# A change to a kernel

A Trainium2 kernel in Tile for eight cores. Each change is traced through the code before it is run; then its result is given, and at the end why.

## The inputs

From the reference program:

~~~python
kernel_name = 'mk_xattn_seq_d1_seqx_r2_4e2fd5'
_drawn_inputs = setup_float32
def setup_float32(seed: int=0):
    np.random.seed(seed)
    _w = jnp.asarray
    def _rec_inputs():
        import jax
        import jax.numpy as jnp
        _rk = jax.random.key(0)
        x = 7.22e-05 + 1 * jax.random.normal(jax.random.fold_in(_rk, 1), (32, 512, 512), jnp.float32)
        _lenS = 512 - jax.random.randint(jax.random.fold_in(_rk, 7), (32,), 0, max(1, 512 // 4) + 1, jnp.int32)
        _lenS2 = 512 - jax.random.randint(jax.random.fold_in(_rk, 8), (32,), 0, max(1, 512 // 4) + 1, jnp.int32)
        _ctx_1024P = jax.random.normal(jax.random.fold_in(_rk, 11), (32, 16, 512), jnp.float32)
        _ctx_1024c = jax.random.dirichlet(jax.random.fold_in(_rk, 511), 0.3 * jnp.ones((16,), jnp.float32), (32, 512))
        _ctx_1024t = jnp.einsum('bsk,bkd->bsd', _ctx_1024c, _ctx_1024P)
        _ctx_1024t = _ctx_1024t * jax.lax.rsqrt(jnp.mean(jnp.square(_ctx_1024t)) + 1e-12) * 0.953939
        ctx_1024 = 4.13588e-05 + 0.999923 * (_ctx_1024t + 0.3 * jax.random.normal(jax.random.fold_in(_rk, 611), (32, 512, 512), jnp.float32))
        return (x, ctx_1024)
    x, ctx_1024 = _rec_inputs()
    def _L0_xattn_setup():
        import jax, jax.numpy as jnp
        import numpy as np
        NH = 16
        key = jax.random.key(0)
        ks = jax.random.split(key, 5)
        B, N, D = (4, 1024, 512)
        return {'tgt': jax.random.normal(ks[0], (B, N, D), dtype=jnp.float32), 'memory': jax.random.normal(ks[1], (B, N, D), dtype=jnp.float32), 'Wq': jax.random.normal(ks[2], (D, D), dtype=jnp.float32) * (1.0 / np.sqrt(D)), 'Wk': jax.random.normal(ks[3], (D, D), dtype=jnp.float32) * (1.0 / np.sqrt(D)), 'Wv': jax.random.normal(ks[4], (D, D), dtype=jnp.float32) * (1.0 / np.sqrt(D))}
    _L0_xattn_all = _L0_xattn_setup()
    _L0_xattn_in = {k: v for k, v in _L0_xattn_all.items() if k in ('Wq', 'Wk', 'Wv')}
    del _L0_xattn_all
    return {'x': x, 'ctx_1024': ctx_1024, 'L0_xattn_Wq': _L0_xattn_in['Wq'], 'L0_xattn_Wk': _L0_xattn_in['Wk'], 'L0_xattn_Wv': _L0_xattn_in['Wv']}
def setup_float32(seed=0):
    import zlib
    import numpy as np
    out = dict(_drawn_inputs(seed))
    spreads = {}
    factors = {}
    for name, (base, spread) in spreads.items():
        noise = np.random.default_rng([zlib.crc32(name.encode()), seed]).standard_normal(out[name].shape)
        drawn = base * np.exp(spread * noise) if base else spread * noise
        out[name] = jnp.asarray(drawn.astype(out[name].dtype))
    for name, factor in factors.items():
        out[name] = (out[name] * factor).astype(out[name].dtype)
    return out
def setup_inputs():
    return {k: jnp.asarray(v).astype(jnp.bfloat16) for k, v in setup_float32(0).items()}
~~~

## The kernel

This version passes the check below.

~~~python
import math
from concourse import bass, mybir
from concourse.libnrt import (
    PhysicalAddress,
    get_dma_mask_from_physical,
    logical_to_physical_core_id,
)
from concourse.masks import make_identity
BF = mybir.dt.bfloat16
F32 = mybir.dt.float32
ACTF = mybir.ActivationFunctionType
ALU = mybir.AluOpType
AX = mybir.AxisListType
P = 128
D = 512
NT = 8
ROWS = 64
SCALE = 1.0 / math.sqrt(32.0)
GROUPS = ((1, 2), (4, 6), (2, 4), (6, 8))
STAGES = ((0,), (1, 2), (3, 4), (5, 6), (7,))
NS = len(STAGES)
NG = len(GROUPS)
NSEM_DST = 4 + NG * (NS - 1)
NX = 4
LATE = (NS - 2, NS - 1)
def input_shard_spec():
    shard = (("core_a", "core_b", "hbm"), None)
    return {"L0_xattn_Wq": shard, "L0_xattn_Wk": shard, "L0_xattn_Wv": shard}
def kernel(tc, ins, outs):
    nc = tc.nc
    x, ctx = ins["x"], ins["ctx_1024"]
    wq, wk, wv = ins["L0_xattn_Wq"], ins["L0_xattn_Wk"], ins["L0_xattn_Wv"]
    out = outs[0]
    with (
        tc.tile_pool(name="sb", bufs=1) as sb,
        tc.tile_pool(name="work", bufs=2) as work,
        tc.tile_pool(name="ps_tp", bufs=3, space=bass.MemoryType.PSUM) as ps_tp,
        tc.tile_pool(name="ps_s", bufs=2, space=bass.MemoryType.PSUM) as ps_s,
        tc.tile_pool(name="ps_k", bufs=1, space=bass.MemoryType.PSUM) as ps_k,
        tc.tile_pool(name="ps_sm", bufs=2, space=bass.MemoryType.PSUM) as ps_sm,
    ):
        ident = sb.tile([P, P], BF, name="ident")
        zeros = sb.tile([P, D], BF, name="zeros")
        wq3 = sb.tile([32, 2, D], BF, name="wq3")
        wk3 = sb.tile([32, 2, D], BF, name="wk3")
        wv3 = sb.tile([32, 2, D], BF, name="wv3")
        ctxs = sb.tile([P, 4, D], BF, name="ctxs")
        x0s = sb.tile([P, 4, D], BF, name="x0s")
        wkT = sb.tile([P, 4, 64], BF, name="wkT")
        wqT = sb.tile([P, 4, 64], BF, name="wqT")
        wvT = sb.tile([P, 4, 64], BF, name="wvT")
        ctxT = [sb.tile([P, 4, P], BF, name=f"ctxT{kb}") for kb in range(4)]
        kTa = sb.tile([64, 3, P], BF, name="kTa")
        kTb = sb.tile([64, P], BF, name="kTb")
        qbd = [sb.tile([64, 2, ROWS], BF, name=f"qbd{t}") for t in range(NT)]
        hmask = sb.tile([64, 2], F32, name="hmask")
        vaug = sb.tile([P, 4, 65], BF, name="vaug")
        warm = sb.tile([P, 1], F32, name="warm")
        xa = sb.tile([P, D], BF, name="xa")
        xe = sb.tile([P, NX, D], BF, name="xe")
        dst_r1 = sb.tile([P, D], BF, name="dst_r1")
        dst_e1 = [sb.tile([P, NX // 2, D], BF, name=f"dst_e1_{i}") for i in range(2)]
        dst_far = sb.tile([P, 6, D], BF, name="dst_far")
        xs, dst = [None], [None]
        att_all = [sb.tile([ROWS if s == NS - 1 else P, 8, 64], BF, name=f"att_all{s}") for s in range(NS)]
        for s in range(1, NS):
            rows = ROWS * len(STAGES[s])
            xs.append(sb.tile([rows, 8 if s in LATE else 4, D], BF, name=f"xs{s}"))
            dst.append([
                sb.tile([rows, hi - (0 if s in LATE and g == 0 else lo), 4 * D], BF, name=f"dst{s}_{g}")
                for g, (lo, hi) in enumerate(GROUPS)
            ])
        shared = [a[:] for a in att_all] + [d[:] for per in dst[1:] for d in per]
        shared += [dst_r1[:], dst_e1[0][:], dst_e1[1][:], dst_far[:]]
        with (
            tc.manual_schedule(),
            tc.collective(
                replica_groups=[list(range(8))], shared_outs=shared, sems=NS + NSEM_DST + 1
            ) as cc,
        ):
            sem_att = cc.sems[:NS]
            sem_r1, sem_e1a, sem_e1b, sem_far = cc.sems[NS : NS + 4]
            sem_dst = [None] + [cc.sems[NS + 4 + NG * s : NS + 4 + NG * (s + 1)] for s in range(NS - 1)]
            sem_loc = cc.sems[NS + NSEM_DST]
            loc = {"bc": 0, "src": []}
            for kb in range(4):
                nc.sync.dma_start(out=ctxs[:, kb], in_=ctx[0, kb * P : (kb + 1) * P])
            nc.sync.dma_start(out=x0s[:, 0], in_=x[0, 0:P])
            for w3, w in ((wk3, wk), (wq3, wq), (wv3, wv)):
                nc.sync.dma_start(out=w3[:], in_=w[:, :].rearrange("(a p) d -> p a d", p=32))
            nc.sync.dma_start(out=x0s[:, 1:4], in_=x[0, P:512].rearrange("(a p) d -> p a d", p=P))
            make_identity(nc, ident[:])
            nc.vector.memset(zeros[:], 0.0)
            nc.vector.memset(warm[:], 0.0)
            nc.scalar.activation(warm[:], warm[:], ACTF.Exp)
            nc.vector.memset(vaug[:, :, 64:65], 1.0)
            nc.vector.memset(hmask[:], 0.0)
            nc.vector.memset(hmask[0:32, 0:1], SCALE)
            nc.vector.memset(hmask[32:64, 1:2], SCALE)
            for s in LATE:
                nc.gpsimd.memset(xs[s][:], 0.0)
            pid = nc.sync.partition_id()
            pid_p = nc.gpsimd.partition_id()
            def load(s):
                r0 = ROWS * STAGES[s][0]
                nc.sync.dma_start(out=xs[s][:], in_=x[bass.ds(4 * pid, 4), r0 : r0 + P].rearrange("b p d -> p b d"))
            load(1)
            nc.sync.dma_start(out=xa[:], in_=x[bass.ds(2 * pid, 2), 0:ROWS])
            for d in range(2):
                nc.sync.dma_start(
                    out=xe[64 * d : 64 * d + 64],
                    in_=x[bass.ds(16 + 8 * (pid & 1) + NX * d, NX), 0:ROWS].rearrange("b p d -> p b d"),
                )
            load(2)
            def load_late(s):
                r0 = ROWS * STAGES[s][0]
                rows = ROWS * len(STAGES[s])
                nc.vector.memset(xs[s][:, 0, 0:1], 0.0)
                nc.vector.memset(xs[s][:, 4, 0:1], 0.0)
                nc.sync.dma_start(
                    out=xs[s][:, 4:8], cond=(pid != 0),
                    in_=x[bass.ds(4 * pid, 4), r0 : r0 + rows].rearrange("b p d -> p b d"),
                )
                nc.sync.dma_start(
                    out=xs[s][:, 0:4], cond=(pid == 1),
                    in_=x[0:4, r0 : r0 + rows].rearrange("b p d -> p b d"),
                )
            def dummies(n):
                ps = ps_s.tile([P, D], F32, name="s", tag="s")
                for _ in range(n):
                    nc.tensor.matmul(ps[:], lhsT=zeros[:, 0:P], rhs=zeros[:], start=True, stop=True)
            def w_tr(src, dst_, copy):
                ps = ps_tp.tile([P, 4, P], BF, name="tps", tag="tps")
                for a in range(2):
                    for c in range(4):
                        nc.tensor.transpose(
                            ps[:, c, 32 * a : 32 * a + 32], src[:, a, c * P : (c + 1) * P], ident[0:32, 0:32]
                        )
                copy(dst_[:], ps[:, :, 0:64])
            def tr(src):
                ps = ps_tp.tile([P, 4, P], BF, name="tps", tag="tps")
                for c in range(4):
                    nc.tensor.transpose(ps[:, c], src[:, c * P : (c + 1) * P], ident[:])
                return ps
            def x_tr(qb, copy):
                ps = tr(x0s[:, qb])
                x0T = work.tile([P, 4, P], BF, name="x0T", tag="x0T")
                copy(x0T[:], ps[:])
                return x0T
            def q_proj(qb, x0T):
                ps = ps_sm.tile([P, 4, 64], F32, name="qps", tag="sm")
                q = ps[0:64, 0:2]
                for c in range(4):
                    nc.tensor.matmul(q, lhsT=wqT[:, c], rhs=x0T[:, c], start=(c == 0), stop=(c == 3))
                def split(i):
                    nc.vector.tensor_mul(
                        qbd[2 * qb + i][:],
                        ps[0:64, i : i + 1].to_broadcast([64, 2, ROWS]),
                        hmask[:].unsqueeze(2).to_broadcast([64, 2, ROWS]),
                    )
                return (lambda: split(0)), (lambda: split(1))
            def k_proj(ps, kb):
                for c in range(4):
                    nc.tensor.matmul(ps, lhsT=wkT[:, c], rhs=ctxT[kb][:, c], start=(c == 0), stop=(c == 3))
            def softmax(s):
                nm = work.tile([P, 1], F32, name="nm", tag="nm")
                nc.vector.tensor_reduce(nm[:], s[:], axis=AX.X, op=ALU.max, negate=True)
                p = work.tile([P, D], BF, name="p", tag="p")
                nc.scalar.activation(p[:], s[:], ACTF.Exp, bias=nm[:], scale=1.0)
                return p
            def scores(t):
                s = ps_s.tile([P, D], F32, name="s", tag="s")
                q = qbd[t][:].rearrange("p h q -> p (h q)")
                nc.tensor.matmul(s[:, 0 : 3 * P], lhsT=q, rhs=kTa[:].rearrange("p a b -> p (a b)"), start=True, stop=True)
                nc.tensor.matmul(s[:, 3 * P : 4 * P], lhsT=q, rhs=kTb[:], start=True, stop=True)
                return s
            def p_tr(p, copy):
                ps = ps_tp.tile([P, 4, P], BF, name="tps", tag="tps")
                for kc in range(4):
                    nc.tensor.transpose(ps[:, kc], p[:, kc * P : (kc + 1) * P], ident[:])
                pt = work.tile([P, 4, P], BF, name="pt", tag="pt")
                copy(pt[:], ps[:])
                return pt
            def pv_mm(pt):
                pv = ps_sm.tile([P, 4, 64], F32, name="pv", tag="sm")
                pv = pv[:].rearrange("p a b -> p (a b)")
                for kc in range(4):
                    nc.tensor.matmul(pv[:, 0:65], lhsT=pt[:, kc], rhs=vaug[:, kc], start=(kc == 0), stop=(kc == 3))
                return pv
            def norm(s, slot, pv):
                att = sb.tile([P, 64], BF, name=f"att{s}_{slot}")
                rec = work.tile([P, 1], F32, name="rec", tag="rec")
                nc.vector.reciprocal(rec[:], pv[:, 64:65])
                nc.vector.tensor_scalar_mul(att[:], pv[:, 0:64], rec[:, 0:1])
                return att
            def bcast(s, slot, att):
                inc = 0
                for h in range(2):
                    for d in range(2) if s == 0 else (slot,):
                        inc += cc.remote_dma_broadcast_einops(
                            att_all[s][64 * d : 64 * d + 64, :, 32 * h : 32 * h + 32],
                            att[64 * h : 64 * h + 64, 32 * h : 32 * h + 32],
                            remote_sem=sem_att[s], repeat="R p f -> S p R f", local_sem=sem_loc,
                        )
                        loc["bc"] += nc.gpsimd.remote_dma_broadcast_local_sem_inc
                loc["src"].append(att[:])
                return inc
            def acquire_att(s, inc):
                cc.wait_inc(sem_att[s], inc, acquire=[att_all[s][:]])
            def add_to(s, t):
                a = att_all[s][:].rearrange("p r f -> p (r f)")
                if len(t.shape) == 3:
                    a = a.unsqueeze(1).to_broadcast([t.shape[0], t.shape[1], D])
                nc.vector.tensor_add(t, t, a)
            def add(s):
                for j in range(0, xs[s].shape[1], 2):
                    add_to(s, xs[s][:, j : j + 2])
            def switch(body):
                for arm in tc.SwitchCoreId([mybir.EngineType.Pool], n=128):
                    lg = arm.logical
                    r = lg % 8
                    phys = lambda q: logical_to_physical_core_id(
                        lg - r + q, arm.node_id_4, trn_type="TRN2"
                    )
                    mask = lambda q: get_dma_mask_from_physical(phys(q), phys(0))
                    count = lambda lo, hi: sum(bin(mask(q)).count("1") for q in range(lo, hi))
                    def put(dst_, src, sem):
                        pa = PhysicalAddress.from_phys(phys(0))
                        cc.remote_dma(
                            dst_, src, remote_sem=sem, local_sem=sem_loc,
                            pid=pa.pnc, routing_id=pa.rid, dma_engine_mask=mask(r),
                        )
                    body(r, count, put)
            def send0(r, count, put):
                if r == 0:
                    cc.wait_inc(sem_r1, count(1, 2), acquire=[dst_r1[:]])
                    cc.wait_inc(sem_far, count(2, 8), acquire=[dst_far[:]])
                elif r == 1:
                    put(dst_r1[:], xa[:], sem_r1)
                else:
                    put(dst_far[:, r - 2], xa[:], sem_far)
            def send0e(i):
                sem = (sem_e1a, sem_e1b)[i]
                def body(r, count, put):
                    if r == 0:
                        cc.wait_inc(sem, count(1, 2), acquire=[dst_e1[i][:]])
                    elif r == 1:
                        put(
                            dst_e1[i][:].rearrange("p j d -> p (j d)"),
                            xe[:, 2 * i : 2 * i + 2].rearrange("p j d -> p (j d)"), sem,
                        )
                return body
            def send(s, last=False):
                def body(r, count, put):
                    if r == 0:
                        for g, (lo, hi) in enumerate(GROUPS):
                            cc.wait_inc(sem_dst[s][g], count(lo, hi), acquire=[dst[s][g][:]])
                    else:
                        g = [i for i, (lo, hi) in enumerate(GROUPS) if lo <= r < hi][0]
                        src = xs[s][:] if s not in LATE or r == 1 else xs[s][:, 4:8]
                        to = dst[s][g][:] if s in LATE and r == 1 else dst[s][g][:, r - GROUPS[g][0]]
                        if s in LATE and r == 1:
                            to = to.rearrange("p r f -> p (r f)")
                        put(to, src.rearrange("p j d -> p (j d)"), sem_dst[s][g])
                    if last:
                        n_local, srcs = loc["bc"], list(loc["src"])
                        if r:
                            n_local += count(r, r + 1) * (NS + 2 * (r == 1))
                            srcs += [xa[:]] + [t[:] for t in xs[1:]] + ([xe[:]] if r == 1 else [])
                        cc.wait_inc(sem_loc, n_local, acquire_for_writing=srcs, block_collective=True)
                switch(body)
            def put_out(dst_, src, pool=False):
                if pool:
                    nc.gpsimd.dma_start(out=dst_, in_=src, cond=(pid_p == 0))
                else:
                    nc.sync.dma_start(out=dst_, in_=src, cond=(pid == 0))
            def store(s, g):
                r0 = ROWS * STAGES[s][0]
                rows = ROWS * len(STAGES[s])
                lo, hi = (0, 1) if g < 0 else GROUPS[g]
                if s in LATE and g == 0:
                    lo = 0
                src = xs[s][:] if g < 0 else dst[s][g][:].rearrange("p r (j d) -> p (r j) d", j=4)
                put_out(out[4 * lo : 4 * hi, r0 : r0 + rows].rearrange("b p d -> p b d"), src)
            def store_xe(j, pool=False):
                put_out(out[16 + j : 24 : NX, 0:ROWS], xe[:, j], pool)
            def store_e1(j, pool=False):
                put_out(out[24 + j : 32 : NX, 0:ROWS], dst_e1[j // 2][:, j % 2], pool)
            def store0_far(d):
                put_out(out[4 + d : 16 : 2, 0:ROWS].rearrange("b p d -> p b d"), dst_far[64 * d : 64 * d + 64])
            V, A = nc.vector.tensor_copy, nc.scalar.copy
            dummies(4)
            for kb in range(4):
                V(ctxT[kb][:], tr(ctxs[:, kb])[:])
            x0T = x_tr(0, V)
            w_tr(wk3, wkT, A)
            w_tr(wq3, wqT, V)
            kpa = ps_k.tile([64, 3, P], F32, name="kpa")
            kpb = ps_sm.tile([P, 4, 64], F32, name="kpb", tag="sm")
            kpb = kpb[0:64, 0:2]
            k_proj(kpa[:, 0], 0)
            k_proj(kpa[:, 1], 1)
            q0, q1 = q_proj(0, x0T)
            k_proj(kpa[:, 2], 2)
            k_proj(kpb, 3)
            q0()
            A(kTa[:], kpa[:])
            V(kTb[:].rearrange("p (a b) -> p a b", a=2), kpb)
            w_tr(wv3, wvT, A)
            probs = {}
            sc0 = scores(0)
            q1()
            sc1 = scores(1)
            probs[0] = softmax(sc0)
            probs[1] = softmax(sc1)
            vps = ps_sm.tile([P, 4, 64], F32, name="vps", tag="sm")
            for kb in range(4):
                for c in range(4):
                    nc.tensor.matmul(
                        vps[:, kb], lhsT=ctxT[kb][:, c], rhs=wvT[:, c], start=(c == 0), stop=(c == 3)
                    )
            A(vaug[:, :, 0:64], vps[:])
            x0T = x_tr(1, V)
            pt0 = p_tr(probs.pop(0), V)
            q2, q3 = q_proj(1, x0T)
            q2()
            pv0 = pv_mm(pt0)
            pt1 = p_tr(probs.pop(1), A)
            sc2 = scores(2)
            acquire_att(0, bcast(0, 0, norm(0, 0, pv0)))
            q3()
            probs[2] = softmax(sc2)
            pv1 = pv_mm(pt1)
            add_to(0, xa[:])
            switch(send0)
            put_out(out[0:2, 0:ROWS], xa[:], True)
            for j in range(2):
                add_to(0, xe[:, j])
            store_xe(0, True)
            store_xe(1)
            switch(send0e(0))
            add_to(0, xe[:, 2:4])
            att1 = norm(1, 0, pv1)
            pv2 = pv_mm(p_tr(probs.pop(2), A))
            att2 = norm(1, 1, pv2)
            store_xe(2, True)
            acquire_att(1, bcast(1, 0, att1) + bcast(1, 1, att2))
            store_xe(3)
            switch(send0e(1))
            put_out(out[2:4, 0:ROWS], dst_r1[:])
            add(1)
            send(1)
            store_e1(0, True)
            store_e1(1)
            store_e1(2, True)
            store_e1(3)
            for d in range(2):
                store0_far(d)
            store(1, -1)
            store(1, 0)
            load_late(3)
            def prepare(qb):
                for f in q_proj(qb, x_tr(qb, A)):
                    f()
            def attend(s):
                inc = 0
                for t in STAGES[s]:
                    if t not in probs:
                        probs[t] = softmax(scores(t))
                for slot, t in enumerate(STAGES[s]):
                    inc += bcast(s, slot, norm(s, slot, pv_mm(p_tr(probs.pop(t), A))))
                acquire_att(s, inc)
            prepare(2)
            attend(2)
            prepare(3)
            attend(3)
            attend(4)
            load_late(4)
            add(2)
            send(2)
            store(1, 1)
            store(2, -1)
            store(2, 0)
            store(1, 2)
            store(1, 3)
            store(2, 1)
            add(3)
            send(3)
            store(3, 0)
            store(2, 2)
            store(2, 3)
            store(3, 1)
            add(4)
            send(4, True)
            store(4, 0)
            store(3, 2)
            store(3, 3)
            store(4, 1)
            store(4, 2)
            store(4, 3)
~~~

## The check

Each version is built for the chip and then run in the instruction-level simulator with its race detector on. The run must end, and the outputs must be finite and agree with the reference within bounds. A version can fail by a data race, a semaphore race, a deadlock, NaN or inf, wrong values, a read of memory that it has not written, or a refusal by the build. The simulator fills memory that was never written with NaN and refuses most reads of bytes that still belong to an earlier tile. Tile gives a tile its slot at its first write; tiles of one tag take their slots in the order in which the code first writes them, while other ready work may be reordered; a deadlock over slots is found when the kernel is built. The race detector takes semaphore waits and drains, with what follows from them, as order. Queue order serves between TensorE's matmuls and transposes, except in the row-tile case below; on another engine it does not order a compute instruction's write after an earlier compute instruction's read, whatever the distance. It also counts as data races, when nothing orders them, two engines on one PSUM bank and 32-partition quadrant, reads included; two matmuls from different row tiles of one tiling mode into one bank and quadrant; and two Pool instructions in which different Q7 cores both read or both write the same 16 partitions, the cores being counted from each operand's start partition. A wait on an engine's compute instruction covers its earlier compute instructions. Most reads of SBUF or PSUM bytes last written under another tensor's name are refused, padding included.

## Change 1, to the kernel above

~~~diff
--- before.py
+++ after.py
@@ -50,11 +50,10 @@
         wqT = sb.tile([P, 4, 64], BF, name="wqT")
         wvT = sb.tile([P, 4, 64], BF, name="wvT")
         ctxT = [sb.tile([P, 4, P], BF, name=f"ctxT{kb}") for kb in range(4)]
-        kTa = sb.tile([64, 3, P], BF, name="kTa")
-        kTb = sb.tile([64, P], BF, name="kTb")
+        kT = [sb.tile([64, n, P], BF, name=f"kT{i}") for i, n in enumerate((2, 1, 1))]
         qbd = [sb.tile([64, 2, ROWS], BF, name=f"qbd{t}") for t in range(NT)]
         hmask = sb.tile([64, 2], F32, name="hmask")
-        vaug = sb.tile([P, 4, 65], BF, name="vaug")
+        vs = sb.tile([P, 4, 64], BF, name="vs")
         warm = sb.tile([P, 1], F32, name="warm")
         xa = sb.tile([P, D], BF, name="xa")
         xe = sb.tile([P, NX, D], BF, name="xe")
@@ -93,7 +92,6 @@
             nc.vector.memset(zeros[:], 0.0)
             nc.vector.memset(warm[:], 0.0)
             nc.scalar.activation(warm[:], warm[:], ACTF.Exp)
-            nc.vector.memset(vaug[:, :, 64:65], 1.0)
             nc.vector.memset(hmask[:], 0.0)
             nc.vector.memset(hmask[0:32, 0:1], SCALE)
             nc.vector.memset(hmask[32:64, 1:2], SCALE)
@@ -147,6 +145,23 @@
                 x0T = work.tile([P, 4, P], BF, name="x0T", tag="x0T")
                 copy(x0T[:], ps[:])
                 return x0T
+            def x_tr_half(i, copy):
+                ps = ps_tp.tile([P, 4, P], BF, name="tps", tag="tps")
+                half = slice(64 * i, 64 * i + 64)
+                for c in range(4):
+                    nc.tensor.transpose(ps[:, c, 0:64], x0s[half, 0, c * P : (c + 1) * P], ident[half, half])
+                x0T = sb.tile([P, 4, ROWS], BF, name=f"x0Th{i}")
+                copy(x0T[:], ps[:, :, 0:64])
+                return x0T
+            def q_half(t, x0T):
+                ps = ps_sm.tile([P, 4, 64], F32, name="qps", tag="sm")
+                for c in range(4):
+                    nc.tensor.matmul(ps[0:64, 0], lhsT=wqT[:, c], rhs=x0T[:, c], start=(c == 0), stop=(c == 3))
+                nc.vector.tensor_mul(
+                    qbd[t][:],
+                    ps[0:64, 0:1].to_broadcast([64, 2, ROWS]),
+                    hmask[:].unsqueeze(2).to_broadcast([64, 2, ROWS]),
+                )
             def q_proj(qb, x0T):
                 ps = ps_sm.tile([P, 4, 64], F32, name="qps", tag="sm")
                 q = ps[0:64, 0:2]
@@ -162,36 +177,44 @@
             def k_proj(ps, kb):
                 for c in range(4):
                     nc.tensor.matmul(ps, lhsT=wkT[:, c], rhs=ctxT[kb][:, c], start=(c == 0), stop=(c == 3))
-            def softmax(s):
+            def softmax(t, s):
                 nm = work.tile([P, 1], F32, name="nm", tag="nm")
                 nc.vector.tensor_reduce(nm[:], s[:], axis=AX.X, op=ALU.max, negate=True)
                 p = work.tile([P, D], BF, name="p", tag="p")
-                nc.scalar.activation(p[:], s[:], ACTF.Exp, bias=nm[:], scale=1.0)
-                return p
+                den = work.tile([P, 1], F32, name="den", tag="den")
+                nc.scalar.activation(p[:], s[:], ACTF.Exp, bias=nm[:], scale=1.0, accum_out=den[:])
+                probs[t] = p, den
             def scores(t):
                 s = ps_s.tile([P, D], F32, name="s", tag="s")
                 q = qbd[t][:].rearrange("p h q -> p (h q)")
-                nc.tensor.matmul(s[:, 0 : 3 * P], lhsT=q, rhs=kTa[:].rearrange("p a b -> p (a b)"), start=True, stop=True)
-                nc.tensor.matmul(s[:, 3 * P : 4 * P], lhsT=q, rhs=kTb[:], start=True, stop=True)
+                k0 = 0
+                for k in kT:
+                    n = k.shape[1] * P
+                    nc.tensor.matmul(
+                        s[:, k0 : k0 + n], lhsT=q, rhs=k[:].rearrange("p a b -> p (a b)"), start=True, stop=True
+                    )
+                    k0 += n
                 return s
-            def p_tr(p, copy):
+            def p_tr(t, copy):
+                p, den = probs.pop(t)
                 ps = ps_tp.tile([P, 4, P], BF, name="tps", tag="tps")
                 for kc in range(4):
                     nc.tensor.transpose(ps[:, kc], p[:, kc * P : (kc + 1) * P], ident[:])
                 pt = work.tile([P, 4, P], BF, name="pt", tag="pt")
                 copy(pt[:], ps[:])
-                return pt
-            def pv_mm(pt):
+                rec = work.tile([P, 1], F32, name="rec", tag="rec", bufs=3)
+                nc.vector.reciprocal(rec[:], den[:])
+                return pt, rec
+            def pv_mm(pt_rec):
+                pt, rec = pt_rec
                 pv = ps_sm.tile([P, 4, 64], F32, name="pv", tag="sm")
-                pv = pv[:].rearrange("p a b -> p (a b)")
                 for kc in range(4):
-                    nc.tensor.matmul(pv[:, 0:65], lhsT=pt[:, kc], rhs=vaug[:, kc], start=(kc == 0), stop=(kc == 3))
-                return pv
-            def norm(s, slot, pv):
+                    nc.tensor.matmul(pv[:, 0], lhsT=pt[:, kc], rhs=vs[:, kc], start=(kc == 0), stop=(kc == 3))
+                return pv, rec
+            def norm(s, slot, pv_rec):
+                pv, rec = pv_rec
                 att = sb.tile([P, 64], BF, name=f"att{s}_{slot}")
-                rec = work.tile([P, 1], F32, name="rec", tag="rec")
-                nc.vector.reciprocal(rec[:], pv[:, 64:65])
-                nc.vector.tensor_scalar_mul(att[:], pv[:, 0:64], rec[:, 0:1])
+                nc.vector.tensor_scalar_mul(att[:], pv[:, 0], rec[:, 0:1])
                 return att
             def bcast(s, slot, att):
                 inc = 0
@@ -289,64 +312,70 @@
             def store0_far(d):
                 put_out(out[4 + d : 16 : 2, 0:ROWS].rearrange("b p d -> p b d"), dst_far[64 * d : 64 * d + 64])
             V, A = nc.vector.tensor_copy, nc.scalar.copy
+            probs = {}
             dummies(4)
             for kb in range(4):
                 V(ctxT[kb][:], tr(ctxs[:, kb])[:])
-            x0T = x_tr(0, V)
             w_tr(wk3, wkT, A)
+            x0T = x_tr_half(0, V)
             w_tr(wq3, wqT, V)
-            kpa = ps_k.tile([64, 3, P], F32, name="kpa")
-            kpb = ps_sm.tile([P, 4, 64], F32, name="kpb", tag="sm")
-            kpb = kpb[0:64, 0:2]
-            k_proj(kpa[:, 0], 0)
-            k_proj(kpa[:, 1], 1)
-            q0, q1 = q_proj(0, x0T)
-            k_proj(kpa[:, 2], 2)
-            k_proj(kpb, 3)
-            q0()
-            A(kTa[:], kpa[:])
-            V(kTb[:].rearrange("p (a b) -> p a b", a=2), kpb)
+            kps = [ps_k.tile([64, k.shape[1], P], F32, name=f"kps{i}") for i, k in enumerate(kT)]
+            k_proj(kps[0][:, 0], 0)
+            k_proj(kps[0][:, 1], 1)
+            A(kT[0][:], kps[0][:])
+            q_half(0, x0T)
+            k_proj(kps[1][:, 0], 2)
+            A(kT[1][:], kps[1][:])
+            k_proj(kps[2][:, 0], 3)
+            V(kT[2][:], kps[2][:])
             w_tr(wv3, wvT, A)
-            probs = {}
             sc0 = scores(0)
-            q1()
-            sc1 = scores(1)
-            probs[0] = softmax(sc0)
-            probs[1] = softmax(sc1)
+            softmax(0, sc0)
+            x0T = x_tr_half(1, V)
             vps = ps_sm.tile([P, 4, 64], F32, name="vps", tag="sm")
             for kb in range(4):
                 for c in range(4):
                     nc.tensor.matmul(
                         vps[:, kb], lhsT=ctxT[kb][:, c], rhs=wvT[:, c], start=(c == 0), stop=(c == 3)
                     )
-            A(vaug[:, :, 0:64], vps[:])
-            x0T = x_tr(1, V)
-            pt0 = p_tr(probs.pop(0), V)
+            q_half(1, x0T)
+            sc1 = scores(1)
+            pt0 = p_tr(0, V)
+            A(vs[:], vps[:])
+            x0T = x_tr(1, A)
+            pv0 = pv_mm(pt0)
             q2, q3 = q_proj(1, x0T)
+            acquire_att(0, bcast(0, 0, norm(0, 0, pv0)))
+            softmax(1, sc1)
             q2()
-            pv0 = pv_mm(pt0)
-            pt1 = p_tr(probs.pop(1), A)
             sc2 = scores(2)
-            acquire_att(0, bcast(0, 0, norm(0, 0, pv0)))
-            q3()
-            probs[2] = softmax(sc2)
-            pv1 = pv_mm(pt1)
             add_to(0, xa[:])
             switch(send0)
-            put_out(out[0:2, 0:ROWS], xa[:], True)
+            put_out(out[0:2, 0:ROWS], xa[:])
+            softmax(2, sc2)
             for j in range(2):
                 add_to(0, xe[:, j])
             store_xe(0, True)
             store_xe(1)
             switch(send0e(0))
+            q3()
             add_to(0, xe[:, 2:4])
-            att1 = norm(1, 0, pv1)
-            pv2 = pv_mm(p_tr(probs.pop(2), A))
-            att2 = norm(1, 1, pv2)
+            att1 = norm(1, 0, pv_mm(p_tr(1, A)))
+            att2 = norm(1, 1, pv_mm(p_tr(2, A)))
             store_xe(2, True)
             acquire_att(1, bcast(1, 0, att1) + bcast(1, 1, att2))
             store_xe(3)
             switch(send0e(1))
+            x2 = x_tr(2, A)
+            q4, q5 = q_proj(2, x2)
+            q4()
+            q5()
+            sc3 = scores(3)
+            softmax(3, sc3)
+            x3 = x_tr(3, A)
+            q6, q7 = q_proj(3, x3)
+            q6()
+            q7()
             put_out(out[2:4, 0:ROWS], dst_r1[:])
             add(1)
             send(1)
@@ -359,23 +388,13 @@
             store(1, -1)
             store(1, 0)
             load_late(3)
-            def prepare(qb):
-                for f in q_proj(qb, x_tr(qb, A)):
-                    f()
-            def attend(s):
+            for s in range(2, NS):
                 inc = 0
-                for t in STAGES[s]:
-                    if t not in probs:
-                        probs[t] = softmax(scores(t))
                 for slot, t in enumerate(STAGES[s]):
-                    inc += bcast(s, slot, norm(s, slot, pv_mm(p_tr(probs.pop(t), A))))
+                    if t + 1 < NT:
+                        softmax(t + 1, scores(t + 1))
+                    inc += bcast(s, slot, norm(s, slot, pv_mm(p_tr(t, A))))
                 acquire_att(s, inc)
-            prepare(2)
-            attend(2)
-            prepare(3)
-            attend(3)
-            attend(4)
-            load_late(4)
             add(2)
             send(2)
             store(1, 1)
@@ -384,10 +403,11 @@
             store(1, 2)
             store(1, 3)
             store(2, 1)
+            load_late(4)
             add(3)
             send(3)
+            store(2, 2)
             store(3, 0)
-            store(2, 2)
             store(2, 3)
             store(3, 1)
             add(4)
~~~

### Trace

**Step 1. The diff by hunk.**
- Tiles: `kTa`/`kTb` become the list `kT` of `[64,2,P]`, `[64,1,P]`, `[64,1,P]`. `vaug` (65 columns) becomes `vs` (64 columns), and the memset of its ones column goes.
- New helpers `x_tr_half` (tag `tps`, SBUF tiles `x0Th0`/`x0Th1`) and `q_half` (tag `sm`).
- `softmax` now fills `probs[t]` with `p` and `den`, the latter from `accum_out`. `scores` runs three matmuls. `p_tr` takes the reciprocal into `rec` with `bufs=3`. `pv_mm` and `norm` lose column 64.
- Main sequence: `kpa` (pool `ps_k`) and `kpb` (tag `sm`) become `kps0..2`, all from `ps_k`. Softmaxes, projections and copies move, and one `put_out` moves to the sync queue.
- Tail: a loop over stages 2 to 4 replaces `attend`. `load_late(4)` moves later, and two stores swap.

**Step 2. Softmax sum.** Does `den` equal what the ones column gave? `nc.scalar.activation(..., accum_out=den[:])` adds the fp32 Exp results along the free dim, 512 keys per row. The old sum used bf16 p, so the difference is rounding only. The Trainium skill's ScalarE activation tables page states that the accumulator output adds fp32 results along the free dim. `den` is [P,1] fp32 in SBUF, written before `reciprocal(rec, den)`, a dependency Tile tracks. Values hold.

**Step 3. Live `p`, `den`, `rec`.** Two slots each for `p` and `den`. Writing order is softmax 0, p_tr 0, softmax 1, softmax 2, p_tr 1, p_tr 2, softmax 3. Softmax 2 takes slot 0 of `p`, whose last reader is p_tr(0), already issued. Softmax 3 takes slot 1 after p_tr(1). In the tail, trip s=2 runs softmax(4), p_tr(3), softmax(5), p_tr(4); the last trip has t=7 and skips softmax(8). At most two are live. `rec` has three slots, and each is read by the next `norm`. No cycle.

**Step 4. Tag `sm`, two slots.** First writes run: qps(0), vps, qps(half 1), pv0, qps(1), pv1, pv2. `vps` takes the second slot, and qps(half 1) takes the first after `tensor_mul`. pv0 needs `vps` released, and `A(vs[:], vps[:])` precedes `pv_mm(pt0)`. qps(1) needs the half-1 projection's read, which has gone by. pv1 needs pv0's `norm`, already issued. pv2 needs `q2` and `q3`, both earlier in the code. Later, qps(2) and qps(3) are drained at once by q4..q7. The chain always releases before it demands.

**Step 5. Tag `s`, two slots.** dummies, sc0, sc1, sc2, sc3, then scores(4) and on. sc2 reuses sc0's slot after softmax(0); sc3 reuses sc1's after softmax(1); scores(4) needs softmax(2). Each reader stands before the reuse.

**Step 6. Half transposes.** `x0s[half, 0, ...]` with i=1 starts at partition 64, and `ident[half, half]` starts there too, so the operands share a row tile; the 64×64 diagonal block is an identity. The output `ps[:, c, 0:64]` has 128 partitions. `copy(x0T[:], ps[:, :, 0:64])` reads only written columns. Could another row tile write that bank meanwhile? Slots of `tps` are separate banks, and reuse follows the copy out of the earlier tile. Nothing overlaps.

**Step 7. qbd and K/V.** `q_half` writes `ps[0:64, 0]` and reads `ps[0:64, 0:1]` broadcast over two heads, giving [64,2,64], equal to `qbd[t]`. In `scores`, k0 runs 0, 256, 384, and ends at 512: one bank, with distinct columns. Each group is a single start/stop matmul, so clearing the bits harms no partial sum. `vs` is fully written by `A(vs[:], vps[:])` before `pv_mm(pt0)`; nothing names column 64 any longer.

**Step 8. PSUM banks.** How much does `ps_k` now take? The pool lines are outside the diff, so the pools remain `ps_tp bufs=3`, `ps_s bufs=2`, `ps_k bufs=1`, `ps_sm bufs=2`. Before, one tag in each pool: 3 + 2 + 1 + 2 = 8 banks, the whole of PSUM. After: `kps = [ps_k.tile([64, k.shape[1], P], F32, name=f"kps{i}") ...]` gives three names without a `tag=`. Do names separate the slots? In the bufs=1 pool `sb`, `ctxT0..3` and `dst{s}_{g}` are made the same way and are all live at once, so a distinct name must be a distinct slot.

**Step 9. Can the three share a bank?** The bytes per partition are 2·128·4 = 1024, 512 and 512, in sum exactly 2048. Unpadded they would fit one bank. But Tile pads each PSUM tile to one bank, and two live tiles never share a bank. So `ps_k` wants three banks and the total is 3 + 2 + 3 + 2 = 10 banks, 20 KiB per partition. The Trainium skill's PSUM page gives 8 banks of 2 KiB, 16 KiB per partition. Two banks are missing.

**Step 10. Could lifetimes rescue it?** The four pools are entered in one `with`, so they are open together, and each keeps `bufs` slots per tag. The `kps` tiles do end early, but `ps_tp`, `ps_s` and `ps_sm` have already taken slots when `k_proj(kps[0][:, 0], 0)` runs. If instead the three names shared one slot, `A(kT[0][:], kps[0][:])` would precede the first write of `kps1`, and the order would work; step 8 shows that names do not share.

**Step 11. Remaining places.** `load_late(4)` now follows `store(2, 1)` and still precedes `add(4)`; `xs[4]` was zeroed by the Pool memset and Tile orders the loads after it. Semaphore counts: bcasts remain one per slot (two halves for stage 0), `loc["bc"]` is summed in Python, and `send(4, True)` stays last, so the local wait still matches. SBUF gains two small x0Th tiles of 512 B and a few [P,1] tiles; growth is small.

**Step 12. Weighing.** Data flow, slot order and semaphores hold. The one fault found is space: ten PSUM banks asked of eight, met at build before any run and independent of schedule. The remaining doubt is whether the pool pads tiles of different names separately. The forecast is that the build refuses the kernel for lack of PSUM.

Verdict before the run: the build refuses it (chance of passing: 13 in 100).

### Result

The version was refused by the build.

~~~text
ValueError: Not enough space for pool "ps_sm" with 4 kb per partition, max_allocated=0 in MemoryType.PSUM. There was 0 banks left
Pool allocated at kernel.py:48
~~~

## Trying a fix

Steps 8 and 9 found this fault: the three untagged `kps` names take three padded banks in `ps_k`. With 3 for `ps_tp` and 2 for `ps_s` all 8 are gone, so `ps_sm`, whose 4 kb are two banks, finds 0 left. The names must share one slot.

~~~diff
--- before.py
+++ after.py
@@ -320,5 +320,5 @@
             x0T = x_tr_half(0, V)
             w_tr(wq3, wqT, V)
-            kps = [ps_k.tile([64, k.shape[1], P], F32, name=f"kps{i}") for i, k in enumerate(kT)]
+            kps = [ps_k.tile([64, k.shape[1], P], F32, name=f"kps{i}", tag="kps") for i, k in enumerate(kT)]
             k_proj(kps[0][:, 0], 0)
             k_proj(kps[0][:, 1], 1)
~~~

One tag with `bufs=1` makes `ps_k` one bank, so PSUM comes to 3 + 2 + 1 + 2 = 8. The new risk is a cycle over that slot, but each copy into `kT[0]` and `kT[1]` stands before the next tile's first matmul, and each tile is fully written before its copy. The other tags keep the order found sound in the trace. What remains is a fault that the early refusal hid, such as one in the moved softmaxes or half transposes. Chance of passing: 84 in 100.

The patched version passed the check.

The run confirms that PSUM fits and that one `kps` slot makes no cycle; the patched version was not run on a chip. The patch cures the fault. It gives up an overlap: blocks 2 and 3 wait for the copy before them. "The names must share one slot" is too strong: one `[64, 4, P]` F32 tile is also one bank. No hunk was tested alone.

## Why change 1 failed

The rule is that each distinct tag in a pool, which is the name where no `tag=` is given, takes `bufs` slots of its own, and that every PSUM slot is padded to whole banks, of which the Trainium skill's PSUM page gives 8. Before the change `ps_k` held one name, `kpa`, and `kpb` borrowed a slot under tag `sm`, so the sum was exactly 8. The three untagged `kps` names raise it to 10.

On a chip. The build refuses this version, so no program exists and nothing reaches a chip.

The trace in hindsight. The forecast was right, by the true cause, in steps 8 and 9.

Step 10 is false where it says that "`ps_tp`, `ps_s` and `ps_sm` have already taken slots when `k_proj(kps[0][:, 0], 0)` runs". The first tile of tag `sm` is first written in `q_half(0, x0T)`, which stands after that call, so only `ps_tp` and `ps_s` had been written. Its remark that the order would work with one shared slot holds: the patched version does that and passed.

Step 11 is false in "one per slot (two halves for stage 0)": `for h in range(2)` splits every stage, so a slot issues two broadcasts, and stage 0 four.

The message settles step 12's doubt about padding: three names left no bank for `ps_sm`. The trace named no second fault, and the run of the patched version showed none.

To carry over. When a change splits one PSUM tile into several names without a shared tag, recount the banks pool by pool as the sum over its tags of each tag's own `bufs`, a name without a tag counting as a tag of its own, and each slot padded to whole banks, even if their bytes together would fit one.
